# A change to a kernel

A Trainium2 kernel in raw Bass. Each change is traced through the code before it is run; then its result is given, and at the end why.

## The inputs

From the reference program:

~~~python
kernel_name = 'mk_hybrid_d1_jaxref_r8_27fb6d'
~~~

The reference program's inputs, by name, type and shape:

~~~text
L0_attn_a_hidden_states: float32 [2, 512, 512]
L0_attn_a_in_proj_w: float32 [18560, 512]
L0_attn_a_conv_w: float32 [10240, 1, 4]
L0_attn_a_conv_b: float32 [10240]
L0_attn_a_dt_bias: float32 [128]
L0_attn_a_A_log: float32 [128]
L0_attn_a_D: float32 [128]
L0_attn_a_norm_w: float32 [8192]
L0_attn_a_out_proj_w: float32 [512, 8192]
L0_attn_b_weight: float32 [512, 512]
L0_attn_b_mask: int32 [512, 512]
L0_ffn_gate_w: float32 [16, 512]
L0_ffn_w_gate_up: float32 [16, 256, 512]
L0_ffn_w_down: float32 [16, 512, 128]
L0_ffn_shared_w_gate_up: float32 [1024, 512]
L0_ffn_shared_w_down: float32 [512, 512]
~~~

## The kernel

This version passes the check below. Parts that the changes do not touch are left out, as marked.

~~~python
import concourse.bass as bass
from concourse import mybir
from contextlib import ExitStack
TOK, HID = 1024, 512
BATCH = 2
SEQ = TOK // BATCH
HEADS, HD, STATE, GROUPS = 128, 64, 128, 8
DIN = HEADS * HD
GW = DIN // GROUPS
GH = HEADS // GROUPS
TAPS = 4
EPS = 1e-5
P = 128
TT = TOK // P
CH = SEQ // P
KT = HID // P
XT = GW // P
CONV = 2 + XT
EXPERTS, SHARED = 16, 4
BLOCKS = EXPERTS + SHARED
def hybrid_layer(nc, x_d, wconv_d, wgate_d, wout_d, wdt_d, cpar_d, gpar_d, dtb_d, alog_d,
                 wsp_d, mask_d, wr_d, wffn_d, out_d, heads_scratch, rows_scratch):
    f32, f32r, bf16 = mybir.dt.float32, mybir.dt.float32r, mybir.dt.bfloat16
    i32, u32 = mybir.dt.int32, mybir.dt.uint32
    ALU = mybir.AluOpType
    ACT = mybir.ActivationFunctionType
    AX = mybir.AxisListType.X
    ctx = ExitStack()
    with ctx:
        def sb(name, shape, dt=f32):
            return ctx.enter_context(nc.sbuf_tensor(name, shape, dt))
        def sem(name):
            return ctx.enter_context(nc.semaphore(name))
        X = sb("X", [P, TT, HID])
        xh = sb("xh", [P, KT, TOK], f32r)
        xl = sb("xl", [P, KT, TOK], f32r)
        NRAW = 4
# ... lines 38 to 42 left out
        cv = sb("cv", [P, 4, SEQ])
        BT = sb("BT", [P, TOK])
        CT = sb("CT", [P, TOK])
        Bt = sb("Bt", [P, TT, P])
        G = sb("G", [P, TT, P])
        Y = sb("Y", [P, TT, GW])
        xs = sb("xs", [P, 3, CH, P])
        xd = sb("xd", [P, 2, CH - 1, P])
        L = sb("L", [P, 4, SEQ])
        S = sb("S", [P, 2, CH - 1, P])
        yo = sb("yo", [P, CH - 1, P])
        gt = sb("gt", [P, 2, HID])
        junk = sb("junk", [P, 2, HID], bf16)
        hp = sb("hp", [P, TT, 5, GH])
        rows = sb("rows", [P, TOK], bf16)
# ... lines 58 to 60 left out
        pick_last = sb("pick_last", [P, P])
# ... lines 62 to 66 left out
        eps_c = sb("eps_c", [P, 2])
        mv = sb("mv", [P, TT, 2])
        bst = sb("bst", [P, TT, 6])
        sd8 = sb("sd8", [P, TT])
        rs8 = sb("rs8", [P, TT])
# ... lines 72 to 90 left out
        bank = [ctx.enter_context(nc.psum_tensor(f"bank{n}", [P, HID], f32)) for n in range(8)]
        TR, LB, DG, SO = 3, (4, 5), 6, 7
        def b4(n):
            return bank[n][:, :].rearrange("p (a b) -> p a b", a=4)
        Yf = Y[:, :, :].rearrange("p a b -> p (a b)")
        HPW = TT * 5 * GH
        hp_all = Yf[:, 0:GROUPS * HPW].rearrange("p (g t k h) -> p g t k h", g=GROUPS, t=TT, k=5)
        c_hm = Yf[:, GROUPS * HPW:GROUPS * HPW + TOK]
        dt_hm = Yf[:, GROUPS * HPW + TOK:GROUPS * HPW + 2 * TOK]
        v_hm = L[:, 0:2, :].rearrange("p a b -> p (a b)")
        u_hm = L[:, 2:4, :].rearrange("p a b -> p (a b)")
        s_hm = xs[:, 0:2, :, :].rearrange("p a b c -> p (a b c)")
        z_hm = G[:, :, :].rearrange("p a b -> p (a b)")
        p_hm = Bt[:, :, :].rearrange("p a b -> p (a b)")
        scanm = BT[:, 0:SEQ]
        cpart = cv[:, 0:3, :].rearrange("p a b -> p (a b)").bitcast(bf16).rearrange("p (a b) -> p a b", a=3)
        tok_c = CT[:, :].rearrange("p (a b) -> p a b", a=TT)
        wsp = Yf[:, 0:KT * HID].rearrange("p (k n) -> p k n", k=KT)
        mski = Yf[:, KT * HID:2 * KT * HID].rearrange("p (k n) -> p k n", k=KT).bitcast(i32)
        mskf = Yf[:, 2 * KT * HID:3 * KT * HID].rearrange("p (k n) -> p k n", k=KT)
        x_in = [sem(f"x_in{n}") for n in range(4)]
        par_in = sem("par_in")
        dtw_in = sem("dtw_in")
        const_ok = sem("const_ok")
        phase = sem("phase")
        scr_out = sem("scr_out")
        ln_st, ln_mv, ln_sd, ln_rs, ln_xn, ln_tr, ln_hi, ln_lo = (sem("ln_" + n) for n in
            ("st", "mv", "sd", "rs", "xn", "tr", "hi", "lo"))
        dve_self = sem("dve_self")
        act_step, pe_step = sem("act_step"), sem("pe_step")
        pool_self = sem("pool_self")
        NCONV, NGATE = CONV * BATCH, 2 * TT
        NBIG = NCONV + NGATE + TT
        UNITS = XT * BATCH
        PIECES = CONV + 2 * KT + XT
        per = {}
        def counted(name, n):
            s = sem(name)
            per[name] = (s, n)
            return name
# ... lines 131 to 138 left out
        EARLY = 9
# ... lines 140 to 146 left out
        row_mm = counted("row_mm", 2 * UNITS)
        fall_ok = counted("fall_ok", 2 * UNITS)
        decay_ok = counted("decay_ok", 2 * UNITS)
        lg_ok = counted("lg_ok", 2 * UNITS)
        xs_ok = counted("xs_ok", UNITS)
        xd_ok = counted("xd_ok", UNITS)
# ... lines 153 to 156 left out
        off_ok = counted("off_ok", UNITS)
# ... lines 158 to 171 left out
        cpar_in, gpar_in, hp_in, rows_in = sem("cpar_in"), sem("gpar_in"), sem("hp_in"), sem("rows_in")
# ... lines 173 to 190 left out
        FIT = BLOCKS // 2
        def inc(instr, name, n=1):
            instr.then_inc(per[name][0], n)
        def now(eng, name, i, n):
            eng.wait_ge(per[name][0], per[name][1] * (i + 1) + n)
        def before(eng, name, i, n):
            eng.wait_ge(per[name][0], per[name][1] * i + n)
        def credit(eng, names):
            for name in names:
                eng.sem_inc(per[name][0], per[name][1])
        def phase_end(eng, n):
            eng.drain().then_inc(phase, 1)
            eng.wait_ge(phase, 4 * n)
        W_SLOT = [0, 1, 2, 3, 4, 5, 6, 7, 8, 9, 2, 3, 4, 5, 0, 1, 8, 9, 2, 3, 4, 5, 6, 7, 8, 9]
        W_LAST = ([2 * p + 2 for p in range(CONV)] + [NCONV + TT] * KT + [NCONV + 2 * TT] * KT + [NBIG] * XT)
        W_TICK = [0, 0] + [2 * p - 3 for p in range(2, CONV)] + [16, 16, 17, 18, 20, 21, 22, 23] \
            + [28, 29, 30, 31, 32, 33, 36, 36]
        def earlier(slots, p):
            for q in range(p - 1, -1, -1):
                if slots[q] == slots[p]:
                    return q, False
            for q in range(len(slots) - 1, p - 1, -1):
                if slots[q] == slots[p]:
                    return q, True
        def w_slot_free(eng, i, p):
            q, prev = earlier(W_SLOT, p)
            (before if prev else now)(eng, big_mm, i, W_LAST[q])
        R_SLOT = [p % NRAW for p in range(PIECES)]
        R_COUNT = [R_SLOT.count(n) for n in range(NRAW)]
        def raw_arrived(eng, i, p):
            n = R_SLOT[p]
            eng.wait_ge(raw_in[n], (i * R_COUNT[n] + R_SLOT[:p + 1].count(n)) * 16)
        def piece_split(eng, i, p, wait=now):
            if p < PIECES - XT:
                wait(eng, w_lo, i, p + 1)
            else:
                wait(eng, wo_lo, i, p - (PIECES - XT) + 1)
        def big_bank(k):
            return k % 3
        def big_bank_free(eng, i, k):
            q, wait = (k - 3, now) if k >= 3 else (max(q for q in range(NBIG) if q % 3 == k), before)
            if q < NCONV:
                wait(eng, taps, i, 3 * q + 3)
            elif q < NCONV + NGATE:
                wait(eng, gate_ok, i, q - NCONV + 1)
            else:
                wait(eng, res_ok, i, q - NCONV - NGATE + 1)
        TR_ORDER = ["B0", "B1", "G0", "G1"] + [f"x{u}" for u in range(UNITS)] \
            + [f"y{t}.{m}" for t in range(TT) for m in range(2)]
        def tr_done(eng, i, what):
            now(eng, tr_mm, i, TR_ORDER.index(what) + 1)
        def tr_bank_free(eng, i, what):
            n = TR_ORDER.index(what)
            last, wait = (TR_ORDER[n - 1], now) if n else (TR_ORDER[-1], before)
            if last[0] == "B":
                wait(eng, tr_act, i, int(last[1]) + 1)
            elif last[0] == "G":
                wait(eng, g_act, i, int(last[1]) + 1)
            elif last[0] == "x":
                wait(eng, tr_act, i, 2 + int(last[1:]) + 1)
            else:
                t, m = map(int, last[1:].split("."))
                wait(eng, y_lo, i, 2 * t + m + 1)
        def conv_done(eng, i, n):
            if n <= EARLY:
                now(eng, conv_early, i, n)
            else:
                now(eng, conv_late, i, n - EARLY)
        T_B, T_G, T_X, A_, B_, C_, D_ = 4, 6, 8, 9, 10, 11, 11
        def unit(u):
            return u // 2, u % 2
        NORM_AT = NCONV + NGATE + 2
        def y_evac(k):
            first = NCONV + NGATE
            if k == first - 3:
                return [(0, 0)]
            if k == first - 1:
                return [(0, 1)]
            t = k - first
            return [(t, 0), (t, 1)] if 1 <= t < TT else []
        def conv_unit(k):
            return k // 2, k % 2
        def gate_unit(k):
            return (k - NCONV) // TT, (k - NCONV) % TT
        PH_LN0, PH_PREP, PH_MIXER, PH_LN1, PH_FFN1, PH_LN2, PH_SP, PH_LN3, PH_FFN2 = range(1, 10)
        PREP = dict(scan=21, tokc=29, diff=30, tables=32, cend=30, act=38)
        FFN_ORDER = [("gu", 0, 0), ("gu", 0, 1), ("dn", 0, 0), ("gu", 1, 0), ("dn", 0, 1), ("gu", 1, 1),
                     ("dn", 1, 0), ("dn", 1, 1)]
        DN_LAST = (TT, 2 * TT)
        A_LAST = (4, 8, 12, 16)
        def dn_index(a, t):
            return a * TT + t
        block = ctx.enter_context(nc.Block())
        @block.sync
        def _(sp):
            xv = x_d.rearrange("(t p) h -> p t h", p=P)
            for n in range(4):
                sp.dma_start(X[:, 2 * n:2 * n + 2, :], xv[:, 2 * n:2 * n + 2, :]).then_inc(x_in[n], 16)
            sp.dma_start(raw[:, 3, :], wdt_d).then_inc(dtw_in, 16)
            sp.dma_start(dtb[:, :], dtb_d).then_inc(par_in, 16)
            sp.dma_start(alog[:, :], alog_d).then_inc(par_in, 16)
            sp.dma_start(rraw[:, :, :], wr_d).then_inc(rt_in, 16)
            sp.wait_ge(dve_self, 1)
            with sp.Fori(0, GROUPS) as i:
                before(sp, taps, i, 3 * NCONV)
                sp.dma_start(cpar[:, :, :], cpar_d[i]).then_inc(cpar_in, 16)
                before(sp, wo_lo, i, XT)
                before(sp, ydiag_ok, i, UNITS)
                sp.dma_start(gpar[:, :], gpar_d[i]).then_inc(gpar_in, 16)
                for p in range(PIECES):
                    q, prev = earlier(R_SLOT, p)
                    piece_split(sp, i, q, before if prev else now)
                    if p < CONV:
                        src = wconv_d[i, p]
                    elif p < CONV + 2 * KT:
                        src = wgate_d[i, p - CONV]
                    else:
                        src = wout_d[i, p - CONV - 2 * KT]
                    sp.dma_start(raw[:, R_SLOT[p], :], src).then_inc(raw_in[R_SLOT[p]], 16)
            now(sp, w_lo, GROUPS - 1, PIECES - XT)
            now(sp, wo_lo, GROUPS - 1, XT)
            for run in range(2):
                if run == 0:
                    sp.wait_ge(phase, 4 * PH_MIXER)
                    sp.dma_start(wsp, wsp_d.rearrange("k p n -> p k n")).then_inc(sp_in, 16)
                    sp.dma_start(mski, mask_d.rearrange("k p n -> p k n")).then_inc(spm_in, 16)
                with sp.Fori(run * FIT, run * FIT + FIT) as i:
                    for p in range(6):
                        if p < NRAW:
                            before(sp, f_lo, i, {0: 5, 1: 6, 2: 3, 3: 4}[p])
                        else:
                            now(sp, f_lo, i, p - NRAW + 1)
                        sp.dma_start(raw[:, p % NRAW, :], wffn_d[(i - run * FIT) * 6 + p]).then_inc(
                            fraw_in[p % NRAW], 16)
            sp.wait_ge(phase, 4 * PH_FFN2)
            sp.dma_start(out_d.rearrange("(t p) h -> p t h", p=P), X[:, :, :]).then_inc(out_done, 16)
            sp.wait_ge(out_done, 16)
        def fraw_arrived(eng, i, p):
            eng.wait_ge(fraw_in[p % NRAW], 16 * (i * (2 if p % NRAW < 2 else 1) + (2 if p >= NRAW else 1)))
        @block.gpsimd
        def _(pool):
            credit(pool, (w_lo, g_ok, conv_vt, conv_late, xd_ok, y_ok, y_gated, f_lo, a_lo))
            steps = [0]
            def step(instr):
                steps[0] += 1
                instr.then_inc(pool_self, 1)
                pool.wait_ge(pool_self, steps[0])
            step(pool.memset(ident[:, :], 0.0))
            step(pool.affine_select(out=ident[:, :], in_=ident[:, :], compare_op=ALU.not_equal, fill=1.0,
                                    base=0, pattern=[[-1, P]], channel_multiplier=1))
            step(pool.memset(pick_last[:, :], 0.0))
            step(pool.affine_select(out=pick_last[:, :], in_=pick_last[:, :], compare_op=ALU.not_equal,
                                    fill=1.0, base=-(P - 1), pattern=[[0, P]], channel_multiplier=1))
            step(pool.memset(causal[:, :], 1.0))
            step(pool.affine_select(out=causal[:, :], in_=causal[:, :], compare_op=ALU.is_ge, fill=0.0,
                                    base=0, pattern=[[1, P]], channel_multiplier=-1))
            step(pool.memset(rows[:, :], 0.0))
            step(pool.memset(pick_head[:, :, :], 0.0))
            for n in range(3):
                step(pool.affine_select(out=pick_head[:, :, :], in_=pick_head[:, :, :],
                                        compare_op=ALU.not_equal, fill=1.0, base=-n * GH,
                                        pattern=[[-1, GH], [0, P]], channel_multiplier=1))
            step(pool.memset(blocks32[:, :], 0.0))
            for q in range(4):
                step(pool.memset(blocks32[32 * q:32 * q + 32, 32 * q:32 * q + 32], 1.0))
            step(pool.iota(iota_i[:, :], pattern=[[1, EXPERTS]], base=0, channel_multiplier=0))
            step(pool.tensor_copy(iota_f[:, :], iota_i[:, :]))
            step(pool.memset(eps_c[:, 0:1], EPS))
            step(pool.memset(eps_c[:, 1:2], 4 * EPS))
            step(pool.memset(scanm, 1.0))
            step(pool.memset(scanm.rearrange("p (a b) -> p a b", a=CH)[:, :, 0:1], 0.0))
            step(pool.memset(comb[:, EXPERTS:BLOCKS, :], 0.5))
            pool.sem_inc(const_ok, 1)
            phase_end(pool, PH_LN0)
            phase_end(pool, PH_PREP)
            with pool.Fori(0, GROUPS) as i:
                for k in range(NBIG + 4):
                    u = k - (B_ - 1)
                    if 0 <= u < UNITS:
                        pair, b = unit(u)
                        if u == 0:
                            pool.wait_ge(hp_in, 16 * (i + 1))
                        now(pool, tr_act, i, 2 + u + 1)
                        if u >= 2:
# ... lines 375 to 425 left out
                    def w_part(p):
                        now(pool, f_hi, i, p + 1)
                        inc(pool.tensor_tensor(wl[:, p, :], raw[:, p % NRAW, :], wh[:, p, :],
                                               ALU.subtract), f_lo)
                    def a_part(j):
                        now(pool, a_hi, i, j + 1)
                        inc(pool.tensor_tensor(al[:, j % 2, :, :].rearrange("p a b -> p (a b)"),
                                               gt[:, j % 2, :],
                                               ah[:, j % 2, :, :].rearrange("p a b -> p (a b)"),
                                               ALU.subtract), a_lo)
# ... lines 436 to 444 left out
        def _(act):
            credit(act, (w_hi, tap0, conv_th, tr_act, g_act, fall_ok, decay_ok, gate_th, sq_ok, nrm_sd, y_hi, f_hi, f_th, a_hi))
            steps = [0]
            def step(instr):
                steps[0] += 1
                instr.then_inc(act_step, 1)
                return steps[0]
            def layer_norm(n):
                act.wait_ge(ln_mv, TT * (n + 1))
                nc.scalar.activation(sd8[:, :], mv[:, :, 1], ACT.Sqrt, bias=eps_c[:, 0:1]).then_inc(ln_sd, 1)
                for t in range(TT):
                    act.wait_ge(ln_tr, n * TT + t + 1)
                    nc.scalar.activation(xh[:, :, t * P:(t + 1) * P], b4(t), ACT.Copy).then_inc(ln_hi, 1)
            act.wait_ge(const_ok, 1)
            layer_norm(0)
            act.wait_ge(dtw_in, 16)
            nc.scalar.activation(wh[:, 0, :], raw[:, 3, :], ACT.Copy).then_inc(act_step, 1)
            steps[0] += 1
            act.wait_ge(par_in, 32)
            step(nc.scalar.activation(acol[:, 0:1], alog[:, :], ACT.Exp))
            phase_end(act, PH_LN0)
            for b in range(BATCH):
                act.wait_ge(pe_step, b + 1)
                n = step(nc.scalar.activation(v_hm[:, b * SEQ:(b + 1) * SEQ], bank[b][:, :], ACT.Identity,
                                              bias=dtb[:, 0:1]))
            act.wait_ge(act_step, n)
            n = step(nc.scalar.activation(u_hm, v_hm, ACT.Abs))
            act.wait_ge(act_step, n)
            n = step(nc.scalar.activation(u_hm, u_hm, ACT.Exp, scale=-1.0))
            act.wait_ge(dve_self, PREP["tokc"])
            act.wait_ge(pe_step, 4)
            for g in range(GROUPS):
                hs = slice(g * GH, (g + 1) * GH)
                step(nc.scalar.activation(hp_all[:, g, :, 2, :], tok_c[:, :, hs], ACT.Exp))
                for m in range(2):
                    n = step(nc.scalar.activation(hp_all[:, g, 4 * m:4 * m + 4, 4, :], b4(6 + m)[:, :, hs],
                                                  ACT.Exp))
            assert n == PREP["cend"], n
            act.wait_ge(dve_self, PREP["diff"])
            for g in range(GROUPS):
                n = step(nc.scalar.activation(hp_all[:, g, :, 3, :], hp_all[:, g, :, 3, :], ACT.Exp))
            assert n == PREP["act"], n
            act.wait_ge(dve_self, PREP["tables"])
            act.dma_start(heads_scratch.rearrange("g p n -> p g n"),
                          Yf[:, 0:GROUPS * HPW].rearrange("p (g n) -> p g n", g=GROUPS)).then_inc(scr_out, 16)
            for n in range(3):
                for g in range(GROUPS):
                    act.dma_start(rows_scratch[g, n * GH:(n + 1) * GH, :],
                                  cpart[g * GH:(g + 1) * GH, n, :]).then_inc(scr_out, 16)
            act.wait_ge(scr_out, 16 * (1 + 3 * GROUPS))
            phase_end(act, PH_PREP)
            with act.Fori(0, GROUPS) as i:
                before(act, off_ok, i, UNITS)
                before(act, xd_ok, i, UNITS)
                before(act, decay_ok, i, 2 * UNITS)
                act.dma_start(hp[:, :, :, :].rearrange("p a b c -> p (a b c)"),
                              heads_scratch[i]).then_inc(hp_in, 16)
                before(act, row_mm, i, 2 * UNITS)
                act.dma_start(rows[0:3 * GH, :], rows_scratch[i]).then_inc(rows_in, 16)
                for k in range(NBIG + 4):
                    if k - T_G in (1, 2):
                        b = k - T_G - 1
                        tr_done(act, i, f"G{b}")
                        if b == 0:
                            before(act, lg_ok, i, 2 * UNITS)
                        inc(nc.scalar.activation(G[:, b * CH:(b + 1) * CH, :], b4(TR), ACT.Copy,
                                                 scale=0.25), g_act)
                    if k - T_B in (1, 2):
# ... lines 513 to 519 left out
                    if 0 <= u < UNITS:
                        pair, b = unit(u)
                        tr_done(act, i, f"x{u}")
                        if u == 0:
                            before(act, tr_mm, i, len(TR_ORDER))
                            before(act, sq_ok, i, NGATE)
                        inc(nc.scalar.activation(Y[:, b * CH:(b + 1) * CH, pair * P:(pair + 1) * P], b4(TR),
                                                 ACT.Copy, scale=0.5), tr_act)
                    for p in range(PIECES):
                        if W_TICK[p] == k:
# ... lines 530 to 537 left out
                    if k < NCONV:
                        tile, b = conv_unit(k)
                        if k == 0:
                            act.wait_ge(cpar_in, 16 * (i + 1))
                        now(act, big_mm, i, k + 1)
                        if tile >= 2 and k - 4 < 4:
                            before(act, tr_mm, i, TR_ORDER.index(f"x{UNITS - 4 + k - 4}") + 1)
                        elif tile >= 2:
                            tr_done(act, i, f"x{k - 8}")
# ... lines 547 to 565 left out
                    if 0 <= u < UNITS:
                        pair, b = unit(u)
                        for h in range(2):
                            n = 2 * u + h
                            if n == 0:
                                act.wait_ge(hp_in, 16 * (i + 1))
                            now(act, row_mm, i, n + 1)
                            if u >= 2:
# ... lines 574 to 623 left out
            for run in range(2):
                if run == 0:
                    act.wait_ge(sp_ok, 1)
                    for kt in range(KT):
                        nc.scalar.activation(wh[:, 6 + kt, :], wsp[:, kt, :], ACT.Copy).then_inc(sp_ok, 1)
                else:
                    layer_norm(2)
# ... lines 631 to 634 left out
                act.wait_ge(rt_dve, run * 3 + 2)
                nc.scalar.activation(pr[:, :, :], pr[:, :, :], ACT.Exp).then_inc(rt_dve, 1)
                with act.Fori(run * FIT, run * FIT + FIT) as i:
                    def w_part(p):
                        fraw_arrived(act, i, p)
                        e, kind = divmod(p, 3)
                        if kind < 2:
                            before(act, u_mm, i, 2 * e + 2)
                        else:
                            before(act, dn_mm, i, DN_LAST[e])
                        inc(nc.scalar.activation(wh[:, p, :], raw[:, p % NRAW, :], ACT.Copy), f_hi)
# ... lines 646 to 668 left out
        def _(dve):
# ... lines 670 to 672 left out
            def step(instr):
                steps[0] += 1
                instr.then_inc(dve_self, 1)
                dve.wait_ge(dve_self, steps[0])
                return steps[0]
            TS, STT, TTn = nc.vector.tensor_scalar, nc.vector.scalar_tensor_tensor, nc.vector.tensor_tensor
            def layer_norm(n):
                for t in range(TT):
                    if n == 0 and t % 2 == 0:
                        dve.wait_ge(x_in[t // 2], 16)
                    nc.vector.bn_stats(bst[:, t, :], X[:, t, :]).then_inc(ln_st, 1)
                for t in range(TT):
                    dve.wait_ge(ln_st, n * TT + t + 1)
                    nc.vector.bn_aggr(mv[:, t, :], bst[:, t, :]).then_inc(ln_mv, 1)
                dve.wait_ge(ln_sd, n + 1)
                nc.vector.reciprocal(rs8[:, :], sd8[:, :]).then_inc(ln_rs, 1)
                dve.wait_ge(ln_rs, n + 1)
                def lo(t):
                    dve.wait_ge(ln_hi, n * TT + t + 1)
                    TTn(xl[:, :, t * P:(t + 1) * P], b4(t), xh[:, :, t * P:(t + 1) * P],
                        ALU.subtract).then_inc(ln_lo, 1)
                for t in range(TT):
                    if t >= 2:
                        dve.wait_ge(ln_tr, n * TT + t - 1)
                    TS(gt[:, t % 2, :], X[:, t, :], mv[:, t, 0:1], rs8[:, t:t + 1], ALU.subtract,
                       ALU.mult).then_inc(ln_xn, 1)
                    if t >= 1:
                        lo(t - 1)
                lo(TT - 1)
            layer_norm(0)
            dve.wait_ge(act_step, 1)
            step(TTn(wl[:, 0, :], raw[:, 3, :], wh[:, 0, :], ALU.subtract))
            dve.wait_ge(act_step, 2)
            step(TS(acol[:, 1:2], acol[:, 0:1], -1.0, None, ALU.mult))
            phase_end(dve, PH_LN0)
            dve.wait_ge(act_step, 6)
            step(TS(s_hm, u_hm, 2.0, None, ALU.add))
            step(nc.vector.reciprocal(s_hm, s_hm))
            step(TTn(s_hm, s_hm, u_hm, ALU.mult))
            step(TTn(z_hm, s_hm, s_hm, ALU.mult))
            step(TS(p_hm, z_hm, 1.0 / 19, None, ALU.mult))
            for n in range(8, 0, -1):
                step(STT(p_hm, p_hm, 1.0 / (2 * n + 1), z_hm, ALU.add, ALU.mult))
            step(STT(p_hm, p_hm, 1.0, s_hm, ALU.add, ALU.mult))
            step(TS(p_hm, p_hm, 2.0, None, ALU.mult))
            step(STT(dt_hm, v_hm, 0.0, p_hm, ALU.max, ALU.add))
            step(TS(p_hm, dt_hm, acol[:, 1:2], None, ALU.mult))
            for b in range(BATCH):
                step(nc.vector.tensor_tensor_scan(c_hm[:, b * SEQ:(b + 1) * SEQ], scanm,
                                                  p_hm[:, b * SEQ:(b + 1) * SEQ], 0.0, ALU.mult, ALU.add))
            assert steps[0] == PREP["scan"], steps
            step(nc.vector.tensor_copy(cpart[:, 0, :], c_hm))
            step(TTn(s_hm, c_hm, cpart[:, 0, :], ALU.subtract))
            step(nc.vector.tensor_copy(cpart[:, 1, :], s_hm))
            step(TTn(z_hm, s_hm, cpart[:, 1, :], ALU.subtract))
            step(nc.vector.tensor_copy(cpart[:, 2, :], z_hm))
            dve.wait_ge(pe_step, 3)
            for m in range(2):
                step(nc.vector.tensor_copy(tok_c[:, 4 * m:4 * m + 4, :], b4(2 + m)))
            for m in range(2):
                for g in range(GROUPS):
                    hs = slice(g * GH, (g + 1) * GH)
                    nc.vector.tensor_copy(hp_all[:, g, 4 * m:4 * m + 4, 0, :], b4(2 + m)[:, :, hs])
                    last = nc.vector.tensor_copy(hp_all[:, g, 4 * m:4 * m + 4, 1, :], b4(4 + m)[:, :, hs])
            step(last)
            assert steps[0] == PREP["tokc"], steps
            dve.wait_ge(act_step, PREP["cend"])
            for g in range(GROUPS):
                for m in range(2):
                    last = TTn(hp_all[:, g, 4 * m:4 * m + 4, 3, :], b4(6 + m)[:, :, g * GH:(g + 1) * GH],
                               tok_c[:, 4 * m:4 * m + 4, g * GH:(g + 1) * GH], ALU.subtract)
            step(last)
            assert steps[0] == PREP["diff"], steps
            dve.wait_ge(act_step, PREP["act"])
            step(TTn(hp_all[:, :, :, 3, :].rearrange("p g t h -> p (g t) h"),
                     hp_all[:, :, :, 3, :].rearrange("p g t h -> p (g t) h"),
                     hp_all[:, :, :, 1, :].rearrange("p g t h -> p (g t) h"), ALU.mult))
            step(TS(hp_all[:, :, :, 2, :].rearrange("p g t h -> p (g t) h"),
                    hp_all[:, :, :, 2, :].rearrange("p g t h -> p (g t) h"), 0.5, None, ALU.mult))
            assert steps[0] == PREP["tables"], steps
            phase_end(dve, PH_PREP)
            with dve.Fori(0, GROUPS) as i:
                for k in range(NBIG + 4):
# ... lines 756 to 833 left out
                    if 0 <= u < UNITS:
                        pair, b = unit(u)
                        now(dve, tr_act, i, 2 + u + 1)
                        if u == 0:
                            dve.wait_ge(hp_in, 16 * (i + 1))
                        if u >= 3:
                            now(dve, diag_mm, i, u - 2)
# ... lines 841 to 871 left out
            for run in range(2):
                if run == 0:
                    dve.wait_ge(sp_in, 16)
                    dve.wait_ge(spm_in, 16)
                    step(nc.vector.tensor_copy(mskf, mski))
                    step(nc.vector.tensor_reduce(
                        msum[:, :, :].rearrange("p k n -> p (k n)"),
                        mskf.rearrange("p k (n b) -> p (k n) b", b=32), axis=AX, op=ALU.add))
                    dve.wait_ge(pe_step, 5)
                    step(TS(mon[:, :, :].rearrange("p k n -> p (k n)"), bank[7][:, 0:KT * HID // 32], 0.0,
                            None, ALU.is_gt))
                    wv = wsp.rearrange("p k (n b) -> p (k n) b", b=32)
                    TTn(wv, wv, mon[:, :, :].rearrange("p k n -> p (k n)").unsqueeze(2)
                        .to_broadcast([P, KT * HID // 32, 32]), ALU.mult).then_inc(sp_ok, 1)
                    for kt in range(KT):
                        dve.wait_ge(sp_ok, 2 + kt)
                        TTn(wl[:, 6 + kt, :], wsp[:, kt, :], wh[:, 6 + kt, :], ALU.subtract)
                    dve.wait_ge(rt_in, 16)
                    step(nc.vector.tensor_copy(rh[:, :, :], rraw[:, :, :]))
                    step(TTn(rl[:, :, :], rraw[:, :, :], rh[:, :, :], ALU.subtract))
                else:
                    layer_norm(2)
                    phase_end(dve, PH_LN2)
                    for t in range(TT):
                        dve.wait_ge(pe_step, 6 + t)
                        last = TTn(X[:, t, :], X[:, t, :], bank[t][:, :], ALU.add)
                    phase_end(dve, PH_SP)
                    layer_norm(3)
                    phase_end(dve, PH_LN3)
                for b in range(BATCH):
                    dve.wait_ge(rt_mm, run * BATCH + b + 1)
                    nc.vector.tensor_copy(gt[0:EXPERTS, b, :], bank[6 + b][0:EXPERTS, :]).then_inc(rt_out, 1)
                dve.wait_ge(rt_tr, run + 1)
                lg = bank[5][:, 0:TT * EXPERTS].rearrange("p (t e) -> p t e", e=EXPERTS)
                nc.vector.tensor_reduce(r8[:, :], lg, axis=AX, op=ALU.max).then_inc(rt_dve, 1)
                dve.wait_ge(rt_dve, run * 3 + 1)
                TTn(pr[:, :, :], lg, r8[:, :].unsqueeze(2).to_broadcast([P, TT, EXPERTS]),
                    ALU.subtract).then_inc(rt_dve, 1)
                dve.wait_ge(rt_dve, run * 3 + 3)
                step(nc.vector.tensor_reduce(r8[:, :], pr[:, :, :], axis=AX, op=ALU.add))
# ... lines 912 to 959 left out
        def _(pe):
            mm = nc.tensor.matmul
            credit(pe, (big_mm, tr_mm, row_mm, st_mm, off_mm, diag_mm, out_half, g_mm, u_mm, dn_mm))
            def three(out, hi, lo, w_hi_, w_lo_, first, last, data_left):
                pairs = ((hi, w_hi_), (hi, w_lo_), (lo, w_hi_)) if data_left else \
                    ((w_hi_, hi), (w_hi_, lo), (w_lo_, hi))
                for n, (l, r) in enumerate(pairs):
                    got = mm(out, l, r, start=first and n == 0, stop=last and n == 2)
                return got
            def layer_norm(n):
                for t in range(TT):
                    pe.wait_ge(ln_xn, n * TT + t + 1)
                    for kt in range(KT):
                        last = nc.tensor.transpose(b4(t)[:, kt, :], gt[:, t % 2, kt * P:(kt + 1) * P],
                                                   ident[:, :])
                    last.then_inc(ln_tr, 1)
            pe.wait_ge(const_ok, 1)
            layer_norm(0)
            phase_end(pe, PH_LN0)
            for b in range(BATCH):
                for kt in range(KT):
                    last = three(bank[b][:, :], xh[:, kt, b * SEQ:(b + 1) * SEQ], xl[:, kt, b * SEQ:(b + 1) * SEQ],
                                 wh[:, 0, kt * P:(kt + 1) * P], wl[:, 0, kt * P:(kt + 1) * P],
                                 kt == 0, kt == KT - 1, False)
                last.then_inc(pe_step, 1)
            pe.wait_ge(dve_self, PREP["scan"])
            for n, src in enumerate((c_hm, dt_hm)):
                for t in range(TT):
                    last = nc.tensor.transpose(b4(2 + 2 * n + t // 4)[:, t % 4, :], src[:, t * P:(t + 1) * P],
                                               ident[:, :])
            last.then_inc(pe_step, 1)
            pe.wait_ge(dve_self, PREP["tokc"])
            for t in range(TT):
                last = mm(b4(6 + t // 4)[:, t % 4, :], pick_last[:, :], tok_c[:, t, :], start=True, stop=True)
            last.then_inc(pe_step, 1)
            phase_end(pe, PH_PREP)
            with pe.Fori(0, GROUPS) as i:
                def y_transpose(t, m):
                    now(pe, y_gated, i, TT * m + t + 1)
                    tr_bank_free(pe, i, f"y{t}.{m}")
                    for j in range(4):
                        col = m * HID + j * P
                        last = nc.tensor.transpose(b4(TR)[:, j, :], Y[:, t, col:col + P], ident[:, :])
                    inc(last, tr_mm)
                for k in range(NBIG):
# ... lines 1005 to 1041 left out
                    if 0 <= u < UNITS:
                        pair, b = unit(u)
                        if u == 0:
                            pe.wait_ge(rows_in, 16 * (i + 1))
                        for h in range(2):
                            n = 2 * u + h
# ... lines 1048 to 1125 left out
            for run in range(2):
                if run == 0:
                    pe.wait_ge(dve_self, PREP["tables"] + 2)
                    mm(bank[7][:, 0:KT * HID // 32], blocks32[:, :], msum[:, :, :].rearrange("p k n -> p (k n)"),
                       start=True, stop=True).then_inc(pe_step, 1)
                    pe.wait_ge(dve_self, PREP["tables"] + 5)
                else:
                    layer_norm(2)
                    phase_end(pe, PH_LN2)
                    for t in range(TT):
                        for kt in range(KT):
                            last = three(bank[t][:, :], xh[:, kt, t * P:(t + 1) * P], xl[:, kt, t * P:(t + 1) * P],
                                         wh[:, 6 + kt, :], wl[:, 6 + kt, :], kt == 0, kt == KT - 1, True)
                        last.then_inc(pe_step, 1)
                    phase_end(pe, PH_SP)
                    layer_norm(3)
# ... lines 1142 to 1190 left out
def kernel(**inputs):
# ... lines 1192 to 1195 left out
    def contraction_first(w):
        return w.T.reshape(w.shape[1] // P, P, w.shape[0]).transpose(1, 0, 2)
# ... lines 1198 to 1202 left out
    def by_group(b, c, xx):
        tail = b.shape[1:]
        return np.concatenate([b.reshape(GROUPS, 1, P, *tail), c.reshape(GROUPS, 1, P, *tail),
                               xx.reshape(GROUPS, XT, P, *tail)], axis=1)
# ... lines 1207 to 1232 left out
    aps = [nc.dram_tensor(k + "_d", v.shape, mybir.dt.from_np(v.dtype), kind="ExternalInput").ap()
           for k, v in arrays.items()]
    out = nc.dram_tensor("out", (TOK, HID), mybir.dt.float32, kind="ExternalOutput").ap()
    heads = nc.dram_tensor("heads_scratch", (GROUPS, P, TT * 5 * GH), mybir.dt.float32, kind="Internal").ap()
    rows = nc.dram_tensor("rows_scratch", (GROUPS, 3 * GH, TOK), mybir.dt.bfloat16, kind="Internal").ap()
# ... lines 1238 to 1241 left out
~~~

## The check

Each version is built for the chip and then run in the instruction-level simulator with its race detector on. The run must end, and the outputs must be finite and agree with the reference within bounds. A version can fail by a data race, a semaphore race, a deadlock, NaN or inf, wrong values, a read of memory that it has not written, or a refusal by the build. The simulator fills memory that was never written with NaN and refuses most reads of bytes that still belong to an earlier tile.

## Change 1, to the kernel above

~~~diff
--- before.py
+++ after.py
@@ -18,6 +18,8 @@
 CONV = 2 + XT
 EXPERTS, SHARED = 16, 4
 BLOCKS = EXPERTS + SHARED
+LOG1P = (1.0, -0.49999905, 0.33330005, -0.24954559, 0.19678117, -0.15311863, 0.10614265, -0.057064202,
+         0.019907162, -0.0032563785)
 def hybrid_layer(nc, x_d, wconv_d, wgate_d, wout_d, wdt_d, cpar_d, gpar_d, dtb_d, alog_d,
                  wsp_d, mask_d, wr_d, wffn_d, out_d, heads_scratch, rows_scratch):
     f32, f32r, bf16 = mybir.dt.float32, mybir.dt.float32r, mybir.dt.bfloat16
@@ -104,7 +106,12 @@
         p_hm = Bt[:, :, :].rearrange("p a b -> p (a b)")
         scanm = BT[:, 0:SEQ]
         cpart = cv[:, 0:3, :].rearrange("p a b -> p (a b)").bitcast(bf16).rearrange("p (a b) -> p a b", a=3)
-        tok_c = CT[:, :].rearrange("p (a b) -> p a b", a=TT)
+        def table(k, m=None):
+            if m is None:
+                return hp_all[:, :, :, k, :].rearrange("p g t h -> p (g t) h")
+            return hp_all[:, :, m * CH:(m + 1) * CH, k, :].rearrange("p g t h -> p t g h")
+        def heads_bank(n):
+            return bank[n][:, :].rearrange("p (t g h) -> p t g h", t=CH, g=GROUPS)
         wsp = Yf[:, 0:KT * HID].rearrange("p (k n) -> p k n", k=KT)
         mski = Yf[:, KT * HID:2 * KT * HID].rearrange("p (k n) -> p k n", k=KT).bitcast(i32)
         mskf = Yf[:, 2 * KT * HID:3 * KT * HID].rearrange("p (k n) -> p k n", k=KT)
@@ -113,7 +120,8 @@
         dtw_in = sem("dtw_in")
         const_ok = sem("const_ok")
         phase = sem("phase")
-        scr_out = sem("scr_out")
+        parts_ok = sem("parts_ok")
+        scr_rows, scr_heads = sem("scr_rows"), sem("scr_heads")
         ln_st, ln_mv, ln_sd, ln_rs, ln_xn, ln_tr, ln_hi, ln_lo = (sem("ln_" + n) for n in
             ("st", "mv", "sd", "rs", "xn", "tr", "hi", "lo"))
         dve_self = sem("dve_self")
@@ -273,7 +281,7 @@
         def gate_unit(k):
             return (k - NCONV) // TT, (k - NCONV) % TT
         PH_LN0, PH_PREP, PH_MIXER, PH_LN1, PH_FFN1, PH_LN2, PH_SP, PH_LN3, PH_FFN2 = range(1, 10)
-        PREP = dict(scan=21, tokc=29, diff=30, tables=32, cend=30, act=38)
+        PREP = dict(dt=13, scan=16, tokc=18, diff=20, tables=22, ec=9, decay=10, cend=12)
         FFN_ORDER = [("gu", 0, 0), ("gu", 0, 1), ("dn", 0, 0), ("gu", 1, 0), ("dn", 0, 1), ("gu", 1, 1),
                      ("dn", 1, 0), ("dn", 1, 1)]
         DN_LAST = (TT, 2 * TT)
@@ -298,6 +306,16 @@
                 before(sp, ydiag_ok, i, UNITS)
                 sp.dma_start(gpar[:, :], gpar_d[i]).then_inc(gpar_in, 16)
                 for p in range(PIECES):
+                    if p == 6:
+                        sp.wait_ge(scr_heads, 16)
+                        before(sp, off_ok, i, UNITS)
+                        before(sp, xd_ok, i, UNITS)
+                        before(sp, fall_ok, i, 2 * UNITS)
+                        sp.dma_start(hp[:, :, :, :].rearrange("p a b c -> p (a b c)"),
+                                     heads_scratch[i]).then_inc(hp_in, 16)
+                        sp.wait_ge(scr_rows, 48)
+                        before(sp, row_mm, i, 2 * UNITS)
+                        sp.dma_start(rows[0:3 * GH, :], rows_scratch[i]).then_inc(rows_in, 16)
                     q, prev = earlier(R_SLOT, p)
                     piece_split(sp, i, q, before if prev else now)
                     if p < CONV:
@@ -335,9 +353,12 @@
                 steps[0] += 1
                 instr.then_inc(pool_self, 1)
                 pool.wait_ge(pool_self, steps[0])
+            step(pool.memset(eps_c[:, 0:1], EPS))
+            step(pool.memset(eps_c[:, 1:2], 4 * EPS))
             step(pool.memset(ident[:, :], 0.0))
             step(pool.affine_select(out=ident[:, :], in_=ident[:, :], compare_op=ALU.not_equal, fill=1.0,
                                     base=0, pattern=[[-1, P]], channel_multiplier=1))
+            pool.sem_inc(const_ok, 1)
             step(pool.memset(pick_last[:, :], 0.0))
             step(pool.affine_select(out=pick_last[:, :], in_=pick_last[:, :], compare_op=ALU.not_equal,
                                     fill=1.0, base=-(P - 1), pattern=[[0, P]], channel_multiplier=1))
@@ -355,13 +376,19 @@
                 step(pool.memset(blocks32[32 * q:32 * q + 32, 32 * q:32 * q + 32], 1.0))
             step(pool.iota(iota_i[:, :], pattern=[[1, EXPERTS]], base=0, channel_multiplier=0))
             step(pool.tensor_copy(iota_f[:, :], iota_i[:, :]))
-            step(pool.memset(eps_c[:, 0:1], EPS))
-            step(pool.memset(eps_c[:, 1:2], 4 * EPS))
             step(pool.memset(scanm, 1.0))
             step(pool.memset(scanm.rearrange("p (a b) -> p a b", a=CH)[:, :, 0:1], 0.0))
             step(pool.memset(comb[:, EXPERTS:BLOCKS, :], 0.5))
-            pool.sem_inc(const_ok, 1)
             phase_end(pool, PH_LN0)
+            pool.wait_ge(dve_self, PREP["scan"])
+            for n, (op, out_, args) in enumerate((
+                    (pool.tensor_copy, cpart[:, 0, :], (c_hm,)),
+                    (pool.tensor_tensor, s_hm, (c_hm, cpart[:, 0, :], ALU.subtract)),
+                    (pool.tensor_copy, cpart[:, 1, :], (s_hm,)),
+                    (pool.tensor_tensor, z_hm, (s_hm, cpart[:, 1, :], ALU.subtract)),
+                    (pool.tensor_copy, cpart[:, 2, :], (z_hm,)))):
+                op(out_, *args).then_inc(parts_ok, 1)
+                pool.wait_ge(parts_ok, n + 1)
             phase_end(pool, PH_PREP)
             with pool.Fori(0, GROUPS) as i:
                 for k in range(NBIG + 4):
@@ -471,36 +498,27 @@
             n = step(nc.scalar.activation(u_hm, v_hm, ACT.Abs))
             act.wait_ge(act_step, n)
             n = step(nc.scalar.activation(u_hm, u_hm, ACT.Exp, scale=-1.0))
+            act.wait_ge(pe_step, 3)
+            for m in range(2):
+                step(nc.scalar.activation(table(1, m), heads_bank(4 + m), ACT.Copy))
             act.wait_ge(dve_self, PREP["tokc"])
-            act.wait_ge(pe_step, 4)
-            for g in range(GROUPS):
-                hs = slice(g * GH, (g + 1) * GH)
-                step(nc.scalar.activation(hp_all[:, g, :, 2, :], tok_c[:, :, hs], ACT.Exp))
-                for m in range(2):
-                    n = step(nc.scalar.activation(hp_all[:, g, 4 * m:4 * m + 4, 4, :], b4(6 + m)[:, :, hs],
-                                                  ACT.Exp))
+            n = step(nc.scalar.activation(table(2), table(0), ACT.Exp))
+            assert n == PREP["ec"], n
+            act.wait_ge(dve_self, PREP["diff"])
+            n = step(nc.scalar.activation(table(3), table(3), ACT.Exp))
+            assert n == PREP["decay"], n
+            for m in range(2):
+                n = step(nc.scalar.activation(table(4, m), heads_bank(6 + m), ACT.Exp))
             assert n == PREP["cend"], n
-            act.wait_ge(dve_self, PREP["diff"])
-            for g in range(GROUPS):
-                n = step(nc.scalar.activation(hp_all[:, g, :, 3, :], hp_all[:, g, :, 3, :], ACT.Exp))
-            assert n == PREP["act"], n
+            act.wait_ge(parts_ok, 5)
+            for n in range(3):
+                act.dma_start(rows_scratch[:, n * GH:(n + 1) * GH, :], cpart[:, n, :]).then_inc(scr_rows, 16)
+            act.wait_ge(act_step, PREP["cend"])
             act.wait_ge(dve_self, PREP["tables"])
             act.dma_start(heads_scratch.rearrange("g p n -> p g n"),
-                          Yf[:, 0:GROUPS * HPW].rearrange("p (g n) -> p g n", g=GROUPS)).then_inc(scr_out, 16)
-            for n in range(3):
-                for g in range(GROUPS):
-                    act.dma_start(rows_scratch[g, n * GH:(n + 1) * GH, :],
-                                  cpart[g * GH:(g + 1) * GH, n, :]).then_inc(scr_out, 16)
-            act.wait_ge(scr_out, 16 * (1 + 3 * GROUPS))
+                          Yf[:, 0:GROUPS * HPW].rearrange("p (g n) -> p g n", g=GROUPS)).then_inc(scr_heads, 16)
             phase_end(act, PH_PREP)
             with act.Fori(0, GROUPS) as i:
-                before(act, off_ok, i, UNITS)
-                before(act, xd_ok, i, UNITS)
-                before(act, decay_ok, i, 2 * UNITS)
-                act.dma_start(hp[:, :, :, :].rearrange("p a b c -> p (a b c)"),
-                              heads_scratch[i]).then_inc(hp_in, 16)
-                before(act, row_mm, i, 2 * UNITS)
-                act.dma_start(rows[0:3 * GH, :], rows_scratch[i]).then_inc(rows_in, 16)
                 for k in range(NBIG + 4):
                     if k - T_G in (1, 2):
                         b = k - T_G - 1
@@ -521,6 +539,7 @@
                         pair, b = unit(u)
                         tr_done(act, i, f"x{u}")
                         if u == 0:
+                            act.wait_ge(scr_heads, 16)
                             before(act, tr_mm, i, len(TR_ORDER))
                             before(act, sq_ok, i, NGATE)
                         inc(nc.scalar.activation(Y[:, b * CH:(b + 1) * CH, pair * P:(pair + 1) * P], b4(TR),
@@ -540,6 +559,8 @@
                         if k == 0:
                             act.wait_ge(cpar_in, 16 * (i + 1))
                         now(act, big_mm, i, k + 1)
+                        if k == 4:
+                            act.wait_ge(scr_rows, 48)
                         if tile >= 2 and k - 4 < 4:
                             before(act, tr_mm, i, TR_ORDER.index(f"x{UNITS - 4 + k - 4}") + 1)
                         elif tile >= 2:
@@ -692,12 +713,13 @@
                     TTn(xl[:, :, t * P:(t + 1) * P], b4(t), xh[:, :, t * P:(t + 1) * P],
                         ALU.subtract).then_inc(ln_lo, 1)
                 for t in range(TT):
+                    if t >= 4:
+                        dve.wait_ge(ln_tr, n * TT + t - 3)
+                    TS(cv[:, t % 4, :], X[:, t, :], mv[:, t, 0:1], rs8[:, t:t + 1], ALU.subtract,
+                       ALU.mult).then_inc(ln_xn, 1)
                     if t >= 2:
-                        dve.wait_ge(ln_tr, n * TT + t - 1)
-                    TS(gt[:, t % 2, :], X[:, t, :], mv[:, t, 0:1], rs8[:, t:t + 1], ALU.subtract,
-                       ALU.mult).then_inc(ln_xn, 1)
-                    if t >= 1:
-                        lo(t - 1)
+                        lo(t - 2)
+                lo(TT - 2)
                 lo(TT - 1)
             layer_norm(0)
             dve.wait_ge(act_step, 1)
@@ -706,49 +728,28 @@
             step(TS(acol[:, 1:2], acol[:, 0:1], -1.0, None, ALU.mult))
             phase_end(dve, PH_LN0)
             dve.wait_ge(act_step, 6)
-            step(TS(s_hm, u_hm, 2.0, None, ALU.add))
-            step(nc.vector.reciprocal(s_hm, s_hm))
-            step(TTn(s_hm, s_hm, u_hm, ALU.mult))
-            step(TTn(z_hm, s_hm, s_hm, ALU.mult))
-            step(TS(p_hm, z_hm, 1.0 / 19, None, ALU.mult))
-            for n in range(8, 0, -1):
-                step(STT(p_hm, p_hm, 1.0 / (2 * n + 1), z_hm, ALU.add, ALU.mult))
-            step(STT(p_hm, p_hm, 1.0, s_hm, ALU.add, ALU.mult))
-            step(TS(p_hm, p_hm, 2.0, None, ALU.mult))
+            step(TS(p_hm, u_hm, LOG1P[-1], None, ALU.mult))
+            for coefficient in reversed(LOG1P[:-1]):
+                step(STT(p_hm, p_hm, coefficient, u_hm, ALU.add, ALU.mult))
             step(STT(dt_hm, v_hm, 0.0, p_hm, ALU.max, ALU.add))
+            assert steps[0] == PREP["dt"], steps
             step(TS(p_hm, dt_hm, acol[:, 1:2], None, ALU.mult))
             for b in range(BATCH):
                 step(nc.vector.tensor_tensor_scan(c_hm[:, b * SEQ:(b + 1) * SEQ], scanm,
                                                   p_hm[:, b * SEQ:(b + 1) * SEQ], 0.0, ALU.mult, ALU.add))
             assert steps[0] == PREP["scan"], steps
-            step(nc.vector.tensor_copy(cpart[:, 0, :], c_hm))
-            step(TTn(s_hm, c_hm, cpart[:, 0, :], ALU.subtract))
-            step(nc.vector.tensor_copy(cpart[:, 1, :], s_hm))
-            step(TTn(z_hm, s_hm, cpart[:, 1, :], ALU.subtract))
-            step(nc.vector.tensor_copy(cpart[:, 2, :], z_hm))
-            dve.wait_ge(pe_step, 3)
+            dve.wait_ge(pe_step, 4)
             for m in range(2):
-                step(nc.vector.tensor_copy(tok_c[:, 4 * m:4 * m + 4, :], b4(2 + m)))
+                step(nc.vector.tensor_copy(table(0, m), heads_bank(2 + m)))
+            assert steps[0] == PREP["tokc"], steps
+            dve.wait_ge(pe_step, 5)
             for m in range(2):
-                for g in range(GROUPS):
-                    hs = slice(g * GH, (g + 1) * GH)
-                    nc.vector.tensor_copy(hp_all[:, g, 4 * m:4 * m + 4, 0, :], b4(2 + m)[:, :, hs])
-                    last = nc.vector.tensor_copy(hp_all[:, g, 4 * m:4 * m + 4, 1, :], b4(4 + m)[:, :, hs])
-            step(last)
-            assert steps[0] == PREP["tokc"], steps
-            dve.wait_ge(act_step, PREP["cend"])
-            for g in range(GROUPS):
-                for m in range(2):
-                    last = TTn(hp_all[:, g, 4 * m:4 * m + 4, 3, :], b4(6 + m)[:, :, g * GH:(g + 1) * GH],
-                               tok_c[:, 4 * m:4 * m + 4, g * GH:(g + 1) * GH], ALU.subtract)
-            step(last)
+                step(TTn(table(3, m), heads_bank(6 + m), table(0, m), ALU.subtract))
             assert steps[0] == PREP["diff"], steps
-            dve.wait_ge(act_step, PREP["act"])
-            step(TTn(hp_all[:, :, :, 3, :].rearrange("p g t h -> p (g t) h"),
-                     hp_all[:, :, :, 3, :].rearrange("p g t h -> p (g t) h"),
-                     hp_all[:, :, :, 1, :].rearrange("p g t h -> p (g t) h"), ALU.mult))
-            step(TS(hp_all[:, :, :, 2, :].rearrange("p g t h -> p (g t) h"),
-                    hp_all[:, :, :, 2, :].rearrange("p g t h -> p (g t) h"), 0.5, None, ALU.mult))
+            dve.wait_ge(act_step, PREP["ec"])
+            step(TS(table(2), table(2), 0.5, None, ALU.mult))
+            dve.wait_ge(act_step, PREP["decay"])
+            step(TTn(table(3), table(3), table(1), ALU.mult))
             assert steps[0] == PREP["tables"], steps
             phase_end(dve, PH_PREP)
             with dve.Fori(0, GROUPS) as i:
@@ -877,7 +878,7 @@
                     step(nc.vector.tensor_reduce(
                         msum[:, :, :].rearrange("p k n -> p (k n)"),
                         mskf.rearrange("p k (n b) -> p (k n) b", b=32), axis=AX, op=ALU.add))
-                    dve.wait_ge(pe_step, 5)
+                    dve.wait_ge(pe_step, 6)
                     step(TS(mon[:, :, :].rearrange("p k n -> p (k n)"), bank[7][:, 0:KT * HID // 32], 0.0,
                             None, ALU.is_gt))
                     wv = wsp.rearrange("p k (n b) -> p (k n) b", b=32)
@@ -893,7 +894,7 @@
                     layer_norm(2)
                     phase_end(dve, PH_LN2)
                     for t in range(TT):
-                        dve.wait_ge(pe_step, 6 + t)
+                        dve.wait_ge(pe_step, 7 + t)
                         last = TTn(X[:, t, :], X[:, t, :], bank[t][:, :], ALU.add)
                     phase_end(dve, PH_SP)
                     layer_norm(3)
@@ -970,7 +971,7 @@
                 for t in range(TT):
                     pe.wait_ge(ln_xn, n * TT + t + 1)
                     for kt in range(KT):
-                        last = nc.tensor.transpose(b4(t)[:, kt, :], gt[:, t % 2, kt * P:(kt + 1) * P],
+                        last = nc.tensor.transpose(b4(t)[:, kt, :], cv[:, t % 4, kt * P:(kt + 1) * P],
                                                    ident[:, :])
                     last.then_inc(ln_tr, 1)
             pe.wait_ge(const_ok, 1)
@@ -982,15 +983,16 @@
                                  wh[:, 0, kt * P:(kt + 1) * P], wl[:, 0, kt * P:(kt + 1) * P],
                                  kt == 0, kt == KT - 1, False)
                 last.then_inc(pe_step, 1)
-            pe.wait_ge(dve_self, PREP["scan"])
-            for n, src in enumerate((c_hm, dt_hm)):
+            for src, first, ready in ((dt_hm, 4, PREP["dt"]), (c_hm, 2, PREP["scan"])):
+                pe.wait_ge(dve_self, ready)
                 for t in range(TT):
-                    last = nc.tensor.transpose(b4(2 + 2 * n + t // 4)[:, t % 4, :], src[:, t * P:(t + 1) * P],
+                    last = nc.tensor.transpose(b4(first + t // CH)[:, t % CH, :], src[:, t * P:(t + 1) * P],
                                                ident[:, :])
-            last.then_inc(pe_step, 1)
+                last.then_inc(pe_step, 1)
             pe.wait_ge(dve_self, PREP["tokc"])
             for t in range(TT):
-                last = mm(b4(6 + t // 4)[:, t % 4, :], pick_last[:, :], tok_c[:, t, :], start=True, stop=True)
+                last = mm(heads_bank(6 + t // CH)[:, t % CH, :, :], pick_last[:, :], hp_all[:, :, t, 0, :],
+                          start=True, stop=True)
             last.then_inc(pe_step, 1)
             phase_end(pe, PH_PREP)
             with pe.Fori(0, GROUPS) as i:
~~~

### Trace

1. Hunks in order.
   - `LOG1P`: ten coefficients.
   - `tok_c` (a view of `CT`) goes; `table(k, m)` views `hp_all` and `heads_bank(n)` views a PSUM bank as (t, g, h).
   - `scr_out` becomes `scr_rows` and `scr_heads`; `parts_ok` is new.
   - `PREP` is renumbered.
   - SP gains the per-group `hp` and `rows` loads at p == 6.
   - Pool: eps and `ident` come first, `const_ok` is raised earlier, and Pool takes over the `cpart` split.
   - ACT: table work is reordered, rows go out as three DMAs, the completion wait leaves PREP, the group loads leave, and two late waits appear.
   - DVE: the layer norm stages through `cv`, four slots instead of two of `gt`; softplus uses a polynomial; PREP shrinks; `pe_step` numbers shift.
   - PE: transposes from `cv`, `dt` before `c`, and a strided moving operand.

2. Do the counts match the asserts? DVE: `wl` is 1 and `acol` 2. The first `TS` on `p_hm` is 3, nine Horner steps reach 12, and `dt_hm` is 13 = `dt`. The `TS` is 14 and the scans 15 and 16 = `scan`. Two copies make 18 = `tokc`, two differences 20 = `diff`, then 21 and 22 = `tables`. ACT: 1, 2, then 3 and 4 for `v_hm`, 5 Abs, 6 Exp, 7 and 8 `table(1, m)`, 9 = `ec`, 10 = `decay`, 12 = `cend`. The later `PREP["tables"] + 2` is `msum` at 24; `+ 5` is `rl` at 27. All agree.

3. `pe_step`: 1 and 2 for the dt projection, 3 after the `dt_hm` transposes, 4 after `c_hm`, 5 after the `pick_last` matmuls, 6 for the mask matmul, 7 + t for the sparse layer. The printed waits (ACT b + 1 and 3; DVE 4, 5, 6, 7 + t) fit. Any further wait in left-out lines is hidden.

4. Is the polynomial right? Horner gives (c10·u + c9)·u … + 1)·u. At u = 1 the partial sums run 1, 0.500001, 0.833301, 0.583755, 0.780537, 0.627418, 0.733561, 0.676496, 0.696404, 0.693147, which is ln 2. Near 0 the slope is 1. With u = exp(-|v|) in (0, 1], this replaces the old atanh series correctly.

5. Does the early `const_ok` expose an unwritten constant? Before the LN0 phase ACT reads `eps_c` and PE reads `ident`; both are stepped before `pool.sem_inc(const_ok, 1)`. `scanm`, `pick_last` and `rows` are used only past `phase_end(…, PH_LN0)`, which needs 4 increments, Pool's included.

6. Layer norm through `cv`. Tile t writes slot t % 4. At t = 4 DVE waits for `ln_tr >= n*TT + 1`, so tile 0 has been transposed; at t = 7 it waits for `+ 4`, tile 3. For the next norm's t < 4, the former norm's `lo(7)` waited on `ln_hi`, which follows all `ln_tr`. `lo(0)` comes after tile 2's write, and the tail covers 6 and 7, so all eight run. No cycle: PE needs only `ln_xn`. `cv` is [P, 4, 512] and HID is 512, so the shape fits. Mixer users of `cv` end before LN1; that exact phase line is left out.

7. Pool's split: it waits `dve_self >= 16`, when both halves of `c_hm` exist. Each of five ops waits for the former's `parts_ok`. `s_hm` (in `xs`) and `z_hm` (in `G`) have no DVE use left, and `p_hm` is in `Bt`. All operands are SBUF, so Pool can reach them. `cv` is free of LN0 reads after the phase.

8. PSUM banks. `dt` goes to 4 and 5, and ACT reads them after `pe_step` 3 while PE writes 2 and 3: different banks. DVE reads 2 and 3 after 4. PE fills 6 and 7 after `tokc`. DVE reads those after 5, and ACT's `table(4, m)` reads the same banks only after `dve_self >= diff`, when DVE's reads are complete. That wait also stands in for ACT's removed `pe_step` wait.

9. Layout: a transposed tile has head g·16 + h on the free axis, matching `heads_bank`. The matmul's rhs `hp_all[:, :, t, 0, :]` is [P, 8, 16] and so is its output. `start=True` clears bits only; earlier columns keep their data, as the Trainium skill's PSUM page states, and nothing accumulates here.

10. Table order. `table(2)` Exp waits for `tokc`; its 0.5 scale waits for `ec`. `table(3)` Exp waits for `diff`; its product waits for `decay`, by when `table(1)` (steps 7, 8) is done. The heads DMA waits for `cend` and `tables`.

11. Are operands legal? `table(k, m)` has t, g, h as three free dims. The Trainium skill describes tensor_tensor as taking 3-D patterns, with channels counted apart from them in the instruction; three free dims fit on that reading. The rows DMA has DRAM side [8, 16, 1024] against SBUF [128, 1024]: equal elements, same order, different dim split. The skill does not say whether the builder compares shapes. The partition stays in dim 0 of the SBUF side, so addressing is sound; this stays a residual risk.

12. The removed `scr_out` wait protected two sources. Heads: `Yf[:, 0:GROUPS*HPW]` is still being read when the mixer starts. The first printed Y write is ACT's x0 evacuation, now behind `act.wait_ge(scr_heads, 16)`. Rows: `cpart` in `cv[:, 0:3]`. The guard `if k == 4: act.wait_ge(scr_rows, 48)` precedes tile 2, the first tile for which the code checks slot reuse through `x{k - 8}`; tiles 0 and 1 are B and C. The destination line itself is hidden. 48 is the full sum of three DMAs, so no partial count can satisfy it.

13. SP's loads. DRAM read-after-write: `scr_heads` 16 and `scr_rows` 48 are waited before reading. Overwrite guards are `off_ok`, `xd_ok`, `fall_ok` and `row_mm` of the former group. `decay_ok` became `fall_ok`: the ACT block waiting on `hp_in` also waits `row_mm`, fitting the fall step. Whether decay also reads `hp` is hidden.

14. Deadlock through SP's order? In group 0, p = 5 needs two split pieces, made at tick 0. The added `p == 6` block awaits only PREP and former-group events. First `hp_in` use on Pool is u = 0 at k = 9, and piece 6 is split at tick 9. In group i, the former group's weights were all issued already, so its units finish without SP. For i = 0, `fall_ok` is credited 32 by ACT, which meets 2·UNITS. No cycle.

15. No fault follows from the printed lines. The riskiest new access is the scratch DMAs still reading `Yf` and `cv` as the mixer begins, closed by the two ACT waits in step 12. Leftover doubt sits in the DMA's unequal dims and the `fall_ok` swap. The forecast is a pass.

Verdict before the run: it passes the check (chance of passing: 77 in 100).

### Result

The version passed the check.

## Why change 1 passed

A near version failed with a data race:

~~~text
PsumBankConflict: PSUM bank conflict (core 0): Activation READ(bank6) and the earlier DVE READ(bank6) both use PSUM bank 6, partitions 0-31, and nothing orders them: the earlier instruction is DVE instruction #52 and engine Activation is only synchronized with DVE instructions through #51.
Prior Instruction I-2613 : DVE TensorTensor wait:S[pe_step]>=5 out=[dt.float32@Y_set+48:[[8192, 128], [80, 4], [640, 8], [1, 16]]] in=[dt.float32@bank6_set:[[512, 128], [1, 512]], dt.float32@Y_set:[[8192, 128], [80, 4], [640, 8], [1, 16]]] op=AluOpType.subtract  update:S[dve_self]++1
[cut]
~~~

From that version to this one:

~~~diff
--- before.py
+++ after.py
@@ -282,5 +282,5 @@
             return (k - NCONV) // TT, (k - NCONV) % TT
         PH_LN0, PH_PREP, PH_MIXER, PH_LN1, PH_FFN1, PH_LN2, PH_SP, PH_LN3, PH_FFN2 = range(1, 10)
-        PREP = dict(dt=13, scan=16, tokc=18, diff=20, tables=22, cend=11, act=12)
+        PREP = dict(dt=13, scan=16, tokc=18, diff=20, tables=22, ec=9, decay=10, cend=12)
         FFN_ORDER = [("gu", 0, 0), ("gu", 0, 1), ("dn", 0, 0), ("gu", 1, 0), ("dn", 0, 1), ("gu", 1, 1),
                      ("dn", 1, 0), ("dn", 1, 1)]
@@ -503,15 +503,16 @@
                 step(nc.scalar.activation(table(1, m), heads_bank(4 + m), ACT.Copy))
             act.wait_ge(dve_self, PREP["tokc"])
-            step(nc.scalar.activation(table(2), table(0), ACT.Exp))
-            act.wait_ge(pe_step, 5)
+            n = step(nc.scalar.activation(table(2), table(0), ACT.Exp))
+            assert n == PREP["ec"], n
+            act.wait_ge(dve_self, PREP["diff"])
+            n = step(nc.scalar.activation(table(3), table(3), ACT.Exp))
+            assert n == PREP["decay"], n
             for m in range(2):
                 n = step(nc.scalar.activation(table(4, m), heads_bank(6 + m), ACT.Exp))
             assert n == PREP["cend"], n
-            act.wait_ge(dve_self, PREP["diff"])
-            n = step(nc.scalar.activation(table(3), table(3), ACT.Exp))
-            assert n == PREP["act"], n
             act.wait_ge(parts_ok, 5)
             for n in range(3):
                 act.dma_start(rows_scratch[:, n * GH:(n + 1) * GH, :], cpart[:, n, :]).then_inc(scr_rows, 16)
+            act.wait_ge(act_step, PREP["cend"])
             act.wait_ge(dve_self, PREP["tables"])
             act.dma_start(heads_scratch.rearrange("g p n -> p g n"),
@@ -746,7 +747,7 @@
                 step(TTn(table(3, m), heads_bank(6 + m), table(0, m), ALU.subtract))
             assert steps[0] == PREP["diff"], steps
-            dve.wait_ge(act_step, PREP["cend"])
+            dve.wait_ge(act_step, PREP["ec"])
             step(TS(table(2), table(2), 0.5, None, ALU.mult))
-            dve.wait_ge(act_step, PREP["act"])
+            dve.wait_ge(act_step, PREP["decay"])
             step(TTn(table(3), table(3), table(1), ALU.mult))
             assert steps[0] == PREP["tables"], steps
~~~

The tightest place is banks 6 and 7 in PREP. PE fills them and raises `pe_step` to 5. DVE then reads them in `step(TTn(table(3, m), heads_bank(6 + m), table(0, m), ALU.subtract))`, and ACT reads them in `nc.scalar.activation(table(4, m), heads_bank(6 + m), ACT.Exp)`. Both are reads, but the Trainium skill's PSUM page says that two engines on one bank and quadrant collide, reads against reads included.

The deciding line is `act.wait_ge(dve_self, PREP["diff"])`, now placed before the two `table(4, m)` steps. `diff` is 20, which both DVE subtractions must have completed.

In the near version ACT waited only for `tokc` and `act.wait_ge(pe_step, 5)`, and the `diff` wait came after the bank reads. The message shows the DVE subtraction waiting on `S[pe_step]>=5` too, so PE released both readers at once, and ACT was synchronized with DVE only through #51 while the reader was #52. The ACT side is likely `table(4, 0)`; its instruction is not printed.

The kernel before the change ordered the same two reads the other way: DVE held its subtraction behind `dve.wait_ge(act_step, PREP["cend"])`.

On a chip. No chip run of this version is shown, and a pass in the simulator leaves that open.

The trace in hindsight. The forecast was right. Step 8 decided it: it found that ACT and DVE both read banks 6 and 7 and closed that with the `diff` wait, which the near version had only after those reads. One detail of step 12 is false: tile 2 checks slot reuse through `x{UNITS - 4 + k - 4}` of the former group, and `x{k - 8}` is first checked at tile 4; the guard at k == 4 still precedes tile 2. Step 15 ranked the scratch DMAs as the riskiest access; the near run shows the bank reads were at least as fragile. The pass settles step 11's doubt about the builder taking the rows DMA with unequal dim splits; the message also prints a DVE TensorTensor with three free dims. It settles step 13's `fall_ok` swap for the simulator only. Steps 3, 6, 12 and 13 leaned partly on left-out lines, and step 13's match of `fall_ok` to the `hp` reader was a guess.

To carry over. When a change reorders table work so that two engines read the same PSUM bank after one producer, check that one reader waits for the other's completion: the producer's semaphore alone does not separate two reads.
